# Attention start-up and idle-fill rework: packed initialisation of the gate operand tiles, later mask and PSUM clears, and a new order of value matmuls and warm-up matmuls

A Trainium2 kernel in Tile, reviewed for correctness before it was run.

## The reference

~~~python
import numpy as np
import jax
import jax.numpy as jnp
def _softmax(x, axis=-1):
    return jax.nn.softmax(x, axis=axis)
def _gelu(x):
    return jax.nn.gelu(x, approximate=True)
def _silu(x):
    return jax.nn.silu(x)
def _sigmoid(x):
    return jax.nn.sigmoid(x)
def _layernorm(x, axis=-1, eps=1e-05):
    m = jnp.mean(x, axis=axis, keepdims=True)
    v = jnp.var(x, axis=axis, keepdims=True)
    return (x - m) / jnp.sqrt(v + eps)
def _scatter_add(tgt, idx, src, axis=0):
    return tgt.at[idx].add(src)
def _segment_sum(src, seg, n):
    return jax.ops.segment_sum(src, seg, n)
kernel_name = 'mk_hybrid_d1_jaxref_r8_c45269'
def setup_inputs(seed: int=0):
    np.random.seed(seed)
    _w = jnp.asarray
    def _L0_attn_a_setup():
        import jax, jax.numpy as jnp
        import numpy as np
        import math
        N_HEAD = 16
        DEG = 2
        EPS = 1e-07
        key = jax.random.key(seed)
        k1, k2 = jax.random.split(key)
        B, T, C = (2, 256, 128)
        x = jax.random.normal(k1, (B, T, C), dtype=jnp.float32)
        W = jax.random.normal(k2, (3 * C + N_HEAD, C), dtype=jnp.float32) * (1.0 / math.sqrt(C))
        return {'x': x, 'W': W}
    _L0_attn_a_in = _L0_attn_a_setup()
    def _L0_attn_b_setup():
        import jax, jax.numpy as jnp
        import numpy as np
        HIDDEN = 128
        EXPAND = 1
        INPUT_DIM = HIDDEN * EXPAND
        CONV_K = 4
        NORM_EPS = 1e-05
        def causal_depthwise_conv(x, w):
            B, T, D = x.shape
            K = w.shape[1]
            xp = jnp.pad(x, ((0, 0), (K - 1, 0), (0, 0)))
            out = jnp.zeros_like(x)
            for k in range(K):
                out = out + xp[:, k:k + T, :] * w[:, k]
            return out
        def hgrn_forward(x, Wi, Wf, Wg, conv_i, conv_f, g_norm_weight, Wo):
            B, T, H = x.shape
            i_raw = jnp.einsum('bth,hd->btd', x, Wi)
            f_raw = jnp.einsum('bth,hd->btd', x, Wf)
            g_raw = jnp.einsum('bth,hd->btd', x, Wg)
            i_raw = causal_depthwise_conv(i_raw, conv_i)
            f_raw = causal_depthwise_conv(f_raw, conv_f)
            forget_gate = jax.nn.sigmoid(f_raw)
            i = jax.nn.silu(i_raw) * (1.0 - forget_gate)
            def step(h, fi):
                f_t, i_t = fi
                h = f_t * h + i_t
                return (h, h)
            h0 = jnp.zeros((B, i.shape[-1]), dtype=x.dtype)
            _, o_rec = jax.lax.scan(step, h0, (forget_gate.swapaxes(0, 1), i.swapaxes(0, 1)))
            o_rec = o_rec.swapaxes(0, 1)
            rms = jax.lax.rsqrt(jnp.mean(o_rec * o_rec, axis=-1, keepdims=True) + NORM_EPS)
            o = o_rec * rms * g_norm_weight * jax.nn.silu(g_raw)
            return jnp.einsum('btd,dh->bth', o, Wo)
        key = jax.random.key(seed)
        ks = jax.random.split(key, 8)
        B, T, H, D = (4, 256, HIDDEN, INPUT_DIM)
        s = 1.0 / np.sqrt(H)
        return {'x': jax.random.normal(ks[0], (B, T, H), dtype=jnp.float32), 'Wi': jax.random.normal(ks[1], (H, D), dtype=jnp.float32) * s, 'Wf': jax.random.normal(ks[2], (H, D), dtype=jnp.float32) * s, 'Wg': jax.random.normal(ks[3], (H, D), dtype=jnp.float32) * s, 'conv_i': jax.random.normal(ks[4], (D, CONV_K), dtype=jnp.float32) * 0.5, 'conv_f': jax.random.normal(ks[5], (D, CONV_K), dtype=jnp.float32) * 0.5, 'g_norm_weight': jnp.ones((D,), dtype=jnp.float32), 'Wo': jax.random.normal(ks[6], (D, H), dtype=jnp.float32) / np.sqrt(D)}
    _L0_attn_b_in = _L0_attn_b_setup()
    def _L0_ffn_setup():
        import jax, jax.numpy as jnp
        import numpy as np
        TOP_K = 2
        NUM_EXPERTS = 8
        DIM = 128
        HIDDEN = 352
        BS, SLEN = (2, 128)
        def _grouped_ffn(x, w1, w2, w3, counts):
            num_experts = w1.shape[0]
            ends = jnp.cumsum(counts)
            starts = ends - counts
            t = jnp.arange(x.shape[0])
            out = jnp.zeros((x.shape[0], w2.shape[-1]), x.dtype)
            for e in range(num_experts):
                m = ((t >= starts[e]) & (t < ends[e])).astype(x.dtype)[:, None]
                xe = x * m
                h = jax.nn.silu(xe @ w1[e]) * (xe @ w3[e])
                out = out + h @ w2[e] * m
            return out
        key = jax.random.key(seed)
        k = jax.random.split(key, 5)
        std = 0.02
        return {'x': jax.random.normal(k[0], (BS, SLEN, DIM), jnp.float32), 'gate_w': jax.random.normal(k[1], (NUM_EXPERTS, DIM), jnp.float32) * std, 'expert_bias': jnp.zeros((NUM_EXPERTS,), jnp.float32), 'w1': jax.random.normal(k[2], (NUM_EXPERTS, DIM, HIDDEN), jnp.float32) * std, 'w2': jax.random.normal(k[3], (NUM_EXPERTS, HIDDEN, DIM), jnp.float32) * std, 'w3': jax.random.normal(k[4], (NUM_EXPERTS, DIM, HIDDEN), jnp.float32) * std}
    _L0_ffn_in = _L0_ffn_setup()
    _d = {'L0_attn_a_x': _L0_attn_a_in['x'], 'L0_attn_a_W': _L0_attn_a_in['W'], 'L0_attn_b_Wi': _L0_attn_b_in['Wi'], 'L0_attn_b_Wf': _L0_attn_b_in['Wf'], 'L0_attn_b_Wg': _L0_attn_b_in['Wg'], 'L0_attn_b_conv_i': _L0_attn_b_in['conv_i'], 'L0_attn_b_conv_f': _L0_attn_b_in['conv_f'], 'L0_attn_b_g_norm_weight': _L0_attn_b_in['g_norm_weight'], 'L0_attn_b_Wo': _L0_attn_b_in['Wo'], 'L0_ffn_gate_w': _L0_ffn_in['gate_w'], 'L0_ffn_expert_bias': _L0_ffn_in['expert_bias'], 'L0_ffn_w1': _L0_ffn_in['w1'], 'L0_ffn_w2': _L0_ffn_in['w2'], 'L0_ffn_w3': _L0_ffn_in['w3']}
    _x0 = _d['L0_attn_a_x']
    _d['L0_attn_a_x'] = jax.random.normal(jax.random.fold_in(jax.random.key(seed), 1), (4, 512, 128), dtype=_x0.dtype)
    del _x0
    return _d
def reference(L0_attn_a_x, L0_attn_a_W, L0_attn_b_Wi, L0_attn_b_Wf, L0_attn_b_Wg, L0_attn_b_conv_i, L0_attn_b_conv_f, L0_attn_b_g_norm_weight, L0_attn_b_Wo, L0_ffn_gate_w, L0_ffn_expert_bias, L0_ffn_w1, L0_ffn_w2, L0_ffn_w3):
    def _L0_attn_a_ref(x, W):
        import jax, jax.numpy as jnp
        import numpy as np
        import math
        N_HEAD = 16
        DEG = 2
        EPS = 1e-07
        B, T, C = x.shape
        nh = N_HEAD
        hs = C // nh
        scale = 1.0 / math.sqrt(hs)
        qkvgr = jnp.einsum('btc,oc->bto', x, W)
        q, k, v = (qkvgr[..., :C], qkvgr[..., C:2 * C], qkvgr[..., 2 * C:3 * C])
        log_g = jax.nn.log_sigmoid(qkvgr[..., 3 * C:].astype(jnp.float32))
        log_G = jnp.cumsum(log_g, axis=1).transpose(0, 2, 1)
        def heads(a):
            return a.reshape(B, T, nh, hs).transpose(0, 2, 1, 3)
        Q, K, V = (heads(q), heads(k), heads(v))
        S = jnp.einsum('bhtd,bhsd->bhts', Q, K)
        Tm = DEG * jnp.log(jnp.abs(S) + EPS) + jnp.log(jnp.float32(scale))
        Z = Tm + log_G[..., :, None] - log_G[..., None, :]
        mask = jnp.tril(jnp.ones((T, T), dtype=bool))
        Z = jnp.where(mask, Z, -jnp.inf)
        Z_rowmax = jax.lax.stop_gradient(jnp.max(Z, axis=-1, keepdims=True))
        P = jnp.exp(Z - Z_rowmax)
        norm = jnp.sum(P, axis=-1)
        O = jnp.einsum('bhts,bhsd->bhtd', P, V)
        y = O / norm[..., None]
        return y.transpose(0, 2, 1, 3).reshape(B, T, C)
    def _L0_attn_b_ref(x, Wi, Wf, Wg, conv_i, conv_f, g_norm_weight, Wo):
        import jax, jax.numpy as jnp
        import numpy as np
        HIDDEN = 128
        EXPAND = 1
        INPUT_DIM = HIDDEN * EXPAND
        CONV_K = 4
        NORM_EPS = 1e-05
        def causal_depthwise_conv(x, w):
            B, T, D = x.shape
            K = w.shape[1]
            xp = jnp.pad(x, ((0, 0), (K - 1, 0), (0, 0)))
            out = jnp.zeros_like(x)
            for k in range(K):
                out = out + xp[:, k:k + T, :] * w[:, k]
            return out
        def hgrn_forward(x, Wi, Wf, Wg, conv_i, conv_f, g_norm_weight, Wo):
            B, T, H = x.shape
            i_raw = jnp.einsum('bth,hd->btd', x, Wi)
            f_raw = jnp.einsum('bth,hd->btd', x, Wf)
            g_raw = jnp.einsum('bth,hd->btd', x, Wg)
            i_raw = causal_depthwise_conv(i_raw, conv_i)
            f_raw = causal_depthwise_conv(f_raw, conv_f)
            forget_gate = jax.nn.sigmoid(f_raw)
            i = jax.nn.silu(i_raw) * (1.0 - forget_gate)
            def step(h, fi):
                f_t, i_t = fi
                h = f_t * h + i_t
                return (h, h)
            h0 = jnp.zeros((B, i.shape[-1]), dtype=x.dtype)
            _, o_rec = jax.lax.scan(step, h0, (forget_gate.swapaxes(0, 1), i.swapaxes(0, 1)))
            o_rec = o_rec.swapaxes(0, 1)
            rms = jax.lax.rsqrt(jnp.mean(o_rec * o_rec, axis=-1, keepdims=True) + NORM_EPS)
            o = o_rec * rms * g_norm_weight * jax.nn.silu(g_raw)
            return jnp.einsum('btd,dh->bth', o, Wo)
        return hgrn_forward(x, Wi, Wf, Wg, conv_i, conv_f, g_norm_weight, Wo)
    def _L0_ffn_ref(x, gate_w, expert_bias, w1, w2, w3):
        import jax, jax.numpy as jnp
        import numpy as np
        TOP_K = 2
        NUM_EXPERTS = 8
        DIM = 128
        HIDDEN = 352
        BS, SLEN = (2, 128)
        def _grouped_ffn(x, w1, w2, w3, counts):
            num_experts = w1.shape[0]
            ends = jnp.cumsum(counts)
            starts = ends - counts
            t = jnp.arange(x.shape[0])
            out = jnp.zeros((x.shape[0], w2.shape[-1]), x.dtype)
            for e in range(num_experts):
                m = ((t >= starts[e]) & (t < ends[e])).astype(x.dtype)[:, None]
                xe = x * m
                h = jax.nn.silu(xe @ w1[e]) * (xe @ w3[e])
                out = out + h @ w2[e] * m
            return out
        bs, slen, dim = x.shape
        num_experts = gate_w.shape[0]
        xf = x.reshape(bs * slen, dim)
        scores = jax.nn.softmax((xf @ gate_w.T).astype(jnp.float32), axis=-1)
        _, sel = jax.lax.top_k(scores + expert_bias, TOP_K)
        top_scores = jnp.take_along_axis(scores, sel, axis=1).reshape(-1)
        sel_flat = sel.reshape(-1)
        counts = jnp.zeros((num_experts,), jnp.int32).at[sel_flat].add(1)
        order = jnp.argsort(sel_flat, stable=True)
        top_scores_sorted = top_scores[order]
        token_idx = order // TOP_K
        routed = xf[token_idx] * top_scores_sorted[:, None].astype(xf.dtype)
        routed_out = _grouped_ffn(routed, w1, w2, w3, counts)
        out = jnp.zeros_like(xf).at[token_idx].add(routed_out)
        return out.reshape(bs, slen, dim)
    x = L0_attn_a_x
    x = x + _L0_attn_a_ref(_layernorm(x, axis=-1), L0_attn_a_W)
    x = x + _L0_ffn_ref(_layernorm(x, axis=-1), L0_ffn_gate_w, L0_ffn_expert_bias, L0_ffn_w1, L0_ffn_w2, L0_ffn_w3)
    x = x + _L0_attn_b_ref(_layernorm(x, axis=-1), L0_attn_b_Wi, L0_attn_b_Wf, L0_attn_b_Wg, L0_attn_b_conv_i, L0_attn_b_conv_f, L0_attn_b_g_norm_weight, L0_attn_b_Wo)
    x = x + _L0_ffn_ref(_layernorm(x, axis=-1), L0_ffn_gate_w, L0_ffn_expert_bias, L0_ffn_w1, L0_ffn_w2, L0_ffn_w3)
    return x
_drawn_inputs = setup_inputs
def setup_inputs(seed=0):
    import zlib
    import numpy as np
    out = dict(_drawn_inputs(seed))
    spreads = {'L0_attn_b_g_norm_weight': (1.0, 0.2), 'L0_ffn_expert_bias': (0.0, 0.8)}
    factors = {'L0_ffn_gate_w': 8.0, 'L0_ffn_w1': 8.0, 'L0_ffn_w2': 8.0, 'L0_ffn_w3': 8.0}
    for name, (base, spread) in spreads.items():
        noise = np.random.default_rng([zlib.crc32(name.encode()), seed]).standard_normal(out[name].shape)
        drawn = base * np.exp(spread * noise) if base else spread * noise
        out[name] = jnp.asarray(drawn.astype(out[name].dtype))
    for name, factor in factors.items():
        out[name] = (out[name] * factor).astype(out[name].dtype)
    return out
~~~

## The kernel before

This version passed the check below.

Parts that the change does not touch are left out, as marked.

~~~python
from contextlib import ExitStack
import concourse.bass as bass
import concourse.tile as tile
from concourse import mybir
from concourse.masks import make_identity
from concourse._compat import with_exitstack
FP = mybir.dt.float32
BF = mybir.dt.bfloat16
I32 = mybir.dt.int32
AF = mybir.ActivationFunctionType
ALU = mybir.AluOpType
AX = mybir.AxisListType
PSUM = bass.MemoryType.PSUM
P = 128
LN_EPS = 1e-5
ATT_EPS = 1e-7
RMS_EPS = 1e-5
NEG = -1.0e30
LOW = -3.0e38
ET = mybir.EngineType
@with_exitstack
def kernel_body(
# ... lines 23 to 39 left out
):
    nc = tc.nc
    B, T, C = x.shape
    NB = T // P
    NH = W.shape[0] - 3 * C
    HS = C // NH
    HV = HS + 1
    NG = NH // 4
    NE, _, HID = w1.shape
    CK = conv_i.shape[1]
    FCH = [(f, min(P, HID - f)) for f in range(0, HID, P)]
    f0l = FCH[-1][0]
    HT = B // 2 * NB
    NS = (2 * HT * P + NE * (P - 1)) // P
    assert T == 4 * P and C == P and HS == 8
    const = ctx.enter_context(tc.tile_pool(name="const", bufs=1))
    resid = ctx.enter_context(tc.tile_pool(name="resid", bufs=B))
    lnp = ctx.enter_context(tc.tile_pool(name="ln", bufs=1))
    rp = ctx.enter_context(tc.tile_pool(name="route", bufs=1))
    ps_r = ctx.enter_context(tc.tile_pool(name="ps_r", bufs=3, space=PSUM))
    ps_1 = ctx.enter_context(tc.tile_pool(name="ps_1", bufs=1, space=PSUM))
    wnat = const.tile([P, 4, C], FP, tag="wnat", name="wnat")
    xs = []
    for b in range(B):
        xb = resid.tile([P, NB, C], FP, tag="x", name=f"x0_{b}")
# ... lines 65 to 71 left out
    gnat = const.tile([NE, C], FP, tag="gnat", name="gnat")
    bias8 = const.tile([P, NE], FP, tag="bias8", name="bias8")
    w13 = const.tile([P, NE, 2, HID], FP, tag="w13", name="w13")
    w2s = const.tile([P, NE, len(FCH), C], FP, tag="w2s", name="w2s")
    hw = const.tile([P, 4, C], FP, tag="hw", name="hw")
    cw = const.tile([P, 2, CK], FP, tag="cw", name="cw")
    gn = const.tile([P, 1], FP, tag="gn", name="gn")
    zero = const.tile([P, C], FP, tag="zero", name="zero")
    xg = [tc.dram_tile([NS * P, C], FP, name=f"xg_{q}") for q in range(2)]
    yg = [tc.dram_tile([NS * P, C], FP, name=f"yg_{q}") for q in range(2)]
    def later_loads():
        nc.sync.dma_start(out=gnat, in_=gate_w)
        nc.sync.dma_start(out=bias8, in_=expert_bias.partition_broadcast(P))
        nc.sync.dma_start(out=cw[:, 0, :], in_=conv_i)
        nc.sync.dma_start(out=cw[:, 1, :], in_=conv_f)
        nc.sync.dma_start(out=gn, in_=g_norm.unsqueeze(1))
        for k, w in enumerate((Wi, Wf, Wg, Wo)):
            nc.sync.dma_start(out=hw[:, k, :], in_=w)
        nc.sync.dma_start(out=w13[:, :, 0, :], in_=w1.rearrange("e c f -> c e f"))
        nc.sync.dma_start(out=w13[:, :, 1, :], in_=w3.rearrange("e c f -> c e f"))
        for k, (f0, fn) in enumerate(FCH):
            nc.sync.dma_start(
                out=w2s[:fn, :, k, :], in_=w2[:, f0 : f0 + fn, :].rearrange("e f c -> f e c")
            )
    def clear(q):
        nc.sync.dma_start(
            out=xg[q].rearrange("(n p) c -> p n c", p=P),
            in_=zero.unsqueeze(1).to_broadcast([P, NS, C]),
        )
    ident = const.tile([P, P], FP, tag="ident", name="ident")
    make_identity(nc, ident)
    ones = const.tile([P, P], FP, tag="ones", name="ones")
    nc.gpsimd.memset(ones, 1.0)
    upto = const.tile([P, P], FP, tag="upto", name="upto")
    nc.gpsimd.affine_select(
        out=upto, in_=ones, pattern=[[1, P]], compare_op=ALU.is_ge, fill=0.0,
        base=0, channel_multiplier=-1,
    )
    after = const.tile([P, P], FP, tag="after", name="after")
    nc.gpsimd.affine_select(
        out=after, in_=ones, pattern=[[-1, P]], compare_op=ALU.is_gt, fill=0.0,
        base=0, channel_multiplier=1,
    )
    negm = const.tile([P, P], FP, tag="negm", name="negm")
    nc.vector.tensor_scalar(negm, upto, -NEG, NEG, ALU.mult, ALU.add)
    negm4 = const.tile([P, 4, P], BF, tag="negm4", name="negm4")
    nc.vector.tensor_copy(negm4, negm.unsqueeze(1).to_broadcast([P, 4, P]))
    identb = const.tile([P, P], BF, tag="identb", name="identb")
    nc.vector.tensor_copy(identb, ident)
    mhalf = const.tile([P, 1], FP, tag="mhalf", name="mhalf")
    nc.vector.memset(mhalf, -0.5)
    aeps = const.tile([P, 1], FP, tag="aeps", name="aeps")
    nc.vector.memset(aeps, ATT_EPS)
    upto_b = const.tile([P, P], BF, tag="upto_b", name="upto_b")
    nc.vector.tensor_tensor(upto_b, upto, ident, ALU.subtract)
    ones_b = const.tile([P, P], BF, tag="ones_b", name="ones_b")
    nc.gpsimd.memset(ones_b, 1.0)
    kidx = const.tile([P, HT], FP, tag="kidx", name="kidx")
    jidx = const.tile([P, NS], FP, tag="jidx", name="jidx")
    nc.gpsimd.iota(
        kidx, pattern=[[P, HT]], base=0, channel_multiplier=0,
        allow_small_or_imprecise_dtypes=True,
    )
    nc.gpsimd.iota(
        jidx, pattern=[[1, NS]], base=0, channel_multiplier=0,
        allow_small_or_imprecise_dtypes=True,
    )
    nc.gpsimd.memset(w2s[HID - f0l :, :, len(FCH) - 1, :], 0.0)
    nc.gpsimd.memset(zero, 0.0)
    eidx = const.tile([P, NE], FP, tag="eidx", name="eidx")
    for e in range(NE):
        nc.gpsimd.memset(eidx[:, e : e + 1], float(e - NE))
    END = object()
    def ring(nm):
        return ps_r.tile([P, 2, T], FP, tag="r", name=nm)
    def run(stream):
        for _ in stream:
            pass
    def chain(*streams):
        for s in streams:
            yield from s
    def both(*streams):
        streams = list(streams)
        while streams:
            streams = [s for s in streams if next(s, END) is not END]
            yield
# ... lines 158 to 160 left out
    def normed(xb, dst, nm):
        st = lnp.tile([P, NB, nc.vector.BN_STATS_DIM], FP, tag="st", name=f"st_{nm}", bufs=2)
        mv = lnp.tile([P, NB, nc.vector.BN_AGGR_DIM], FP, tag="mv", name=f"mv_{nm}", bufs=2)
# ... lines 164 to 167 left out
        rs = lnp.tile([P, NB], FP, tag="rs", name=f"rs_{nm}", bufs=2)
        nc.gpsimd.tensor_scalar(rs, mv[:, :, 1], LN_EPS, None, ALU.add)
        nc.gpsimd.tensor_tensor(rs, rs, mhalf[:, 0:1].to_broadcast([P, NB]), ALU.pow)
        yield
        for n in range(NB):
            nc.vector.tensor_scalar(
                dst[:, n, :], xb[:, n, :], mv[:, n, 0:1], rs[:, n : n + 1],
                ALU.subtract, ALU.mult,
            )
        yield
    def turned(dst, xn, nm):
# ... lines 179 to 181 left out
        nc.scalar.copy(dst, ps)
    def busy(ps, n):
        for _ in range(n):
            nc.tensor.matmul(
                ps, ident, ident.unsqueeze(1).to_broadcast([P, ps.shape[1] // P, P]),
                start=True, stop=True,
            )
    gT = const.tile([P, NE], FP, tag="gT", name="gT")
    hsel = const.tile([P, NG], FP, tag="hsel", name="hsel")
    wT = const.tile([P, 4, P], FP, tag="wT", name="wT")
    wfk = const.tile([P, CK, C], FP, tag="wfk", name="wfk")
    def weights():
        pw = ring("pw")
        p4 = pw[:, 0, :].rearrange("p (k c) -> p k c", k=4)
        for k in range(3):
            nc.tensor.transpose(p4[:, k, :], wnat[:, k, :], ident)
        nc.tensor.transpose(p4[:, 3, :NH], wnat[:NH, 3, :], ident[:NH, :NH])
        nc.scalar.copy(wT[:, 0:3, :], p4[:, 0:3, :])
        nc.scalar.copy(wT[:, 3, :NH], p4[:, 3, :NH])
        nc.vector.tensor_reduce(
            hsel, ident.rearrange("p (j g d) -> p g j d", g=NG, d=HS), AX.XY, ALU.add
        )
    def later_weights():
        pw = ring("pw2")
        nc.tensor.transpose(pw[:, 0, 0:NE], gnat, ident[:NE, :NE])
        nc.vector.tensor_copy(gT, pw[:, 0, 0:NE])
        dg = rp.tile([P, CK, C], FP, tag="xn", name="dg")
        nc.gpsimd.tensor_tensor(
            dg, ident.unsqueeze(1).to_broadcast([P, CK, C]),
            cw[:, 1, :].unsqueeze(2).to_broadcast([P, CK, C]), ALU.mult,
        )
        yield
        pc = ring("pc")[:, 0, :]
        nc.tensor.matmul(pc, ones, dg, start=True, stop=True)
        nc.vector.tensor_tensor(
            wfk, pc.rearrange("p (k c) -> p k c", k=CK),
            hw[:, 1, :].unsqueeze(1).to_broadcast([P, CK, C]), ALU.mult,
        )
        yield
    def attention(first_half_done):
        ctx_a = ExitStack()
        ap1 = ctx_a.enter_context(tc.tile_pool(name="a1", bufs=1))
        ap2 = ctx_a.enter_context(tc.tile_pool(name="a2", bufs=2))
        od = ps_1.tile([P, T], FP, tag="od", name="od")
        oo = ps_1.tile([P, T], FP, tag="oo", name="oo")
        spare, oo = oo[:, (NB - 1) * P :], oo[:, 0 : (NB - 1) * P]
        nc.vector.memset(od, 0.0)
        nc.vector.memset(oo, 0.0)
        gst = []
        for k in range(2):
            gs = ap1.tile([P, 4, T], BF, tag=f"gs{k}", name=f"gs{k}")
            gt = ap1.tile([P, 4, T], BF, tag=f"gt{k}", name=f"gt{k}")
            gst.append((gs, gt))
        pairs = [(i, j) for j in range(NB - 1) for i in range(j + 1, NB)]
        NF = NB - 1
        made = {}
        def gates(b):
            xn = ap1.tile([P, NB, C], FP, tag="xn", name=f"xn_a{b}")
            yield from normed(xs[b], xn, f"a{b}")
            xnT = ap1.tile([P, T], FP, tag="xnT", name=f"xnT_{b}")
            turned(xnT, xn, f"a{b}")
            yield
            pr = ring(f"pr_{b}")
            for n in range(NB):
                cols = slice(n * P, (n + 1) * P)
                nc.tensor.matmul(
                    pr[:, 0, n * NH : (n + 1) * NH], xnT[:, cols], wT[:, 3, :NH],
                    start=True, stop=True,
                )
            for n in range(NB):
                cols = slice(n * P, (n + 1) * P)
                nc.tensor.matmul(pr[:, 1, cols], xnT[:, cols], wT[:, 2, :], start=True, stop=True)
            r = pr[:, 0, 0 : NB * NH]
            lq = ap1.tile([P, NB * NH], FP, tag="lq", name=f"lq_{b}")
            rneg = ap1.tile([P, NB * NH], FP, tag="rneg", name=f"rneg_{b}")
            nc.vector.tensor_scalar(lq, r, 0.0, None, ALU.min)
            nc.vector.scalar_tensor_tensor(rneg, lq, 2.0, r, ALU.mult, ALU.subtract)
            nc.scalar.activation(rneg, rneg, AF.Exp)
            nc.scalar.activation(rneg, rneg, AF.Ln, bias=ones[:, 0:1])
            v = ap2.tile([P, NB, NH, HV], FP, tag="v", name=f"v_{b}", bufs=3)
            nc.gpsimd.memset(v[:, :, :, HS:HV], 1.0)
            nc.scalar.copy(
                v.rearrange("p n h w -> p (n h) w")[:, :, 0:HS],
                pr[:, 1, :].rearrange("p (n h d) -> p (n h) d", n=NB, d=HS),
            )
            yield
            nc.vector.tensor_tensor(lq, lq, rneg, ALU.subtract)
            pp = ring(f"pqk_{b}")
            for w in range(2):
                nc.tensor.matmul(pp[:, w, :], wT[:, w, :], xnT, start=True, stop=True)
            qT = ap2.tile([P, T], FP, tag="qT", name=f"qT_{b}", bufs=3)
            nc.scalar.copy(qT, pp[:, 0, :])
            yield
            kf = ap2.tile([P, T], FP, tag="kf", name=f"kf_{b}", bufs=3)
            nc.vector.tensor_copy(kf, pp[:, 1, :])
            yield
            pg = ring(f"pG_{b}")
            n0, n1, n2 = NB * NH, NF * NH, (NF - 1) * NH
            pe = pg[:, 0, 0 : n0 + n1 + n2]
            nc.tensor.matmul(pe[:, 0:n0], upto, lq, start=True, stop=True)
            nc.tensor.matmul(pe[:, n0 : n0 + n1], after, lq[:, 0:n1], start=True, stop=True)
            nc.tensor.matmul(pe[:, n0 + n1 :], ones, lq[:, NH : NH + n2], start=True, stop=True)
            G3 = ap1.tile([P, 3, NB * NH], BF, tag="G3", name=f"G3_{b}")
            rest = ap1.tile([P, NB * NH], FP, tag="rest", name=f"rest_{b}")
# ... lines 286 to 296 left out
            ab = ap2.tile([P, NF * NH + n1 + n2], FP, tag="ab", name=f"ab_{b}", bufs=3)
# ... lines 298 to 302 left out
            GT = ap1.tile([NB * NH, 3, P], BF, tag="GT", name=f"GT_{b}")
            nc.scalar.copy(GT, pt3)
            gd = tc.dram_tile([NB * NH, 3, P], BF, name=f"gd_{b}")
            nc.sync.dma_start(out=gd, in_=GT)
            gs, gt = gst[b % 2]
            other = nc.scalar if b == 0 else nc.sync
            for g in range(NG):
# ... lines 310 to 317 left out
            yb = ap2.tile([P, NB, NH, HV], FP, tag="yb", name=f"yb_{b}", bufs=3)
            o = ap2.tile([P, len(pairs), NH, HV], FP, tag="vo", name=f"vo_{b}", bufs=3)
# ... lines 320 to 322 left out
            for k, (i, j) in enumerate(pairs):
                if i == j + 1:
                    src, by = v[:, j, :, :], NF + j
                else:
                    src, by = o[:, k - 1, :, :], 2 * NF + i - 2
                nc.gpsimd.tensor_tensor(
                    o[:, k, :, :], src, a3[:, by, :].unsqueeze(2).to_broadcast([P, NH, HV]),
                    ALU.mult,
                )
                if k % 2:
# ... lines 333 to 337 left out
        ROUND = (
# ... lines 339 to 342 left out
        AT = {(t, 0): (0, t * P) for t in range(NB)}
        AT.update({(1, 1): (1, 0), (2, 1): (1, P), (3, 1): (1, 2 * P), (3, 3): (1, 3 * P)})
        AT.update({(2, 2): (2, 0), (3, 2): (2, P)})
        def keys(b, g):
            kT = ap2.tile([P, T], FP, tag="kT", name=f"kT_{b}_{g}")
            nc.gpsimd.tensor_scalar(kT, made[b][1], hsel[:, g : g + 1], None, ALU.mult)
            return kT
        def decay(b, g, half, dec):
            gs, gt = gst[b % 2]
            pd = ring(f"pd_{b}_{g}_{half}")
            for k in range(2):
                i = 2 * half + k
                nc.tensor.matmul(pd[:, k, :], identb, negm4, start=True, stop=False)
                for hh in range(4):
                    r, t = slice(32 * g, 32 * g + 6), slice(i * P, (i + 1) * P)
# ... lines 358 to 361 left out
            nc.scalar.activation(
                dec[:, 2 * half : 2 * half + 2, :, :],
                pd.rearrange("p k (h t) -> p k h t", h=4), AF.Exp,
            )
        def scores(b, g, qT, kT, rnd):
# ... lines 367 to 377 left out
            for pair in range(2):
                pa = ap2.tile([P, 2, n], FP, tag=f"p{rnd}{pair}", name=f"p_{b}_{g}_{rnd}_{pair}")
# ... lines 380 to 385 left out
        def faded(pas, rnd, dec):
            for pair, pa in enumerate(pas):
# ... lines 388 to 391 left out
                else:
                    d, e = pa[:, :, 0:P], dec[:, rnd, hs, :]
                nc.gpsimd.tensor_tensor(d, d, e, ALU.mult)
        def values(g, v, o, tiles, jobs):
            for i, j in jobs:
                rnd, c = AT[i, j]
                for hh in range(4):
# ... lines 399 to 401 left out
                    if i == j:
                        nc.tensor.matmul(
                            od[rows, i * P : (i + 1) * P], v[:, i, h, :], p,
                            start=True, stop=True,
                        )
                    else:
                        nc.tensor.matmul(
                            oo[rows, (i - 1) * P : i * P], o[:, pairs.index((i, j)), h, :], p,
                            start=(j == 0), stop=(j == i - 1),
                        )
        def sums(b, g):
            oos = ap2.tile([P, (NB - 1) * P], FP, tag="oos", name=f"oos_{b}_{g}")
            nc.vector.tensor_copy(oos, oo)
            ods = ap2.tile([P, T], FP, tag="ods", name=f"ods_{b}_{g}")
            nc.scalar.copy(ods, od)
            return oos, ods
        def outputs(b, g, ab, yb, oos, ods):
            pt = ring(f"pt_{b}_{g}").rearrange("p k (n c) -> p (k n) c", c=P)
            for i in range(NB - 1):
                nc.tensor.transpose(pt[:, NB + i, :], oos[:, i * P : (i + 1) * P], ident)
            for i in range(NB):
                nc.tensor.transpose(pt[:, i, :], ods[:, i * P : (i + 1) * P], ident)
            pt = pt.rearrange("p n (h w) -> p n h w", h=4)
            yo = ap1.tile([P, NB - 1, 4, HV], FP, tag="yo", name=f"yo_{b}_{g}")
            nc.vector.tensor_tensor(
                yo, pt[:, NB : 2 * NB - 1, :, 0:HV],
                ab[:, 0 : NB - 1, g::NG].unsqueeze(3).to_broadcast([P, NB - 1, 4, HV]),
                ALU.mult,
            )
            nc.vector.tensor_copy(yb[:, 0, g::NG, :], pt[:, 0, :, 0:HV])
            nc.vector.tensor_tensor(yb[:, 1:, g::NG, :], pt[:, 1:NB, :, 0:HV], yo, ALU.add)
        def finish(b, yb):
            rc = ap1.tile([P, NB * NH], FP, tag="rc", name=f"rc_{b}")
            y = yb.rearrange("p n h w -> p (n h) w")
            nc.vector.reciprocal(rc, y[:, :, HS])
            yield
            nc.vector.tensor_tensor(
                y[:, :, 0:HS], y[:, :, 0:HS],
                rc.unsqueeze(2).to_broadcast([P, NB * NH, HS]), ALU.mult,
            )
            yield
            x4 = xs[b].rearrange("p n (h d) -> p (n h) d", d=HS)
            nc.vector.tensor_tensor(x4, x4, y[:, :, 0:HS], ALU.add)
            yield
        steps = [(b, g) for b in range(B) for g in range(NG)]
        NST = len(steps)
        kts, decs, got = {}, {}, {}
        ahead = [gates(b) for b in range(B)]
        ends, second = [], iter(())
        next(ahead[0])
        next(ahead[0])
        for k in range(2):
            nc.vector.memset(gst[k][0], 1.0)
            nc.vector.memset(gst[k][1], -1.0)
        busy(ring("busy_1")[:, 0, :], 2)
        next(ahead[0])
        busy(ring("busy_2")[:, 0, :], 1)
        while 0 not in made:
            next(ahead[0])
        kts[0] = keys(*steps[0])
        later_loads()
        def point(n, k):
            for b, st in enumerate(ahead):
                if NG * (b - 1) - 3 <= n < NG * max(b, 1) and (b < 2 or k % 2):
                    next(st, None)
            if k % 2 == 0:
                for st in ends:
                    next(st, None)
            if n > 2 * NG + 2 or (n, k) == (2 * NG + 2, 3):
                next(second, None)
        def decays(n):
            decs[n] = ap2.tile([P, NB, 4, P], FP, tag="dec", name=f"dec_{n}")
            for half in range(2):
                busy(spare, 2 - half)
                decay(*steps[n], half, decs[n])
        for n in range(NST + 2):
            on, prev = n < NST, 0 <= n - 1 < NST
            b, g = steps[min(n, NST - 1)]
            if n + 1 < NST:
                kts[n + 1] = keys(*steps[n + 1])
            tiles = got[n] = {}
            if on:
                tiles[0] = scores(b, g, made[b][0], kts[n], 0)
                squared(tiles[0])
            if prev:
                vb, vg = steps[n - 1]
                v, o = made[vb][2:4]
                values(vg, v, o, got[n - 1], ((0, 0), (1, 0), (2, 0), (1, 1), (2, 1)))
            point(n, 0)
            if on:
                tiles[1] = scores(b, g, made[b][0], kts[n], 1)
                squared(tiles[1])
                if n == 0:
                    decays(0)
                faded(tiles[0], 0, decs[n])
            if prev:
                values(vg, v, o, got[n - 1], ((3, 0), (3, 1), (2, 2), (3, 2), (3, 3)))
            point(n, 1)
            if on:
                tiles[2] = scores(b, g, made[b][0], kts[n], 2)
            if prev:
                copied = sums(vb, vg)
            if n + 1 < NST:
                decays(n + 1)
            point(n, 2)
            if on:
                squared(tiles[2])
                for r in (1, 2):
                    faded(tiles[r], r, decs[n])
            if n >= 2:
                tb, tg = steps[n - 2]
                outputs(tb, tg, *made[tb][4:6], *last)
                if tg == NG - 1:
                    ends.append(finish(tb, made[tb][5]))
            if prev:
                last = copied
            point(n, 3)
            if n == NG:
                run(later_weights())
                second = first_half_done()
                clear(0)
                clear(1)
        for st in ends:
            run(st)
        run(second)
        ctx_a.close()
    def seqs(q):
        return list(range(q * B // 2, (q + 1) * B // 2))
    dummy = const.tile([P, 1], FP, tag="dummy", name="dummy")
    def route(gen, q, got):
        nm = f"{gen}_{q}"
        xn = rp.tile([P, HT, C], FP, tag="xn", name=f"xn_{nm}")
        bs = seqs(q)
        for k, b in enumerate(bs):
            yield from normed(xs[b], xn[:, k * NB : (k + 1) * NB, :], f"f{nm}_{k}")
        xnT = rp.tile([P, HT, P], FP, tag="xnT", name=f"xnT_{nm}")
        for k in range(len(bs)):
            turned(
                xnT[:, k * NB : (k + 1) * NB, :].rearrange("p n t -> p (n t)"),
                xn[:, k * NB : (k + 1) * NB, :], f"{nm}_{k}",
            )
# ... lines 543 to 546 left out
        def small(tag, dt=FP):
            return rp.tile([P, HT, NE], dt, tag=tag, name=f"{tag}_{nm}")
        def col(tag, dt=FP):
            return rp.tile([P, HT], dt, tag=tag, name=f"{tag}_{nm}")
        def wide(c):
            return c.unsqueeze(2).to_broadcast([P, HT, NE])
        def each(c):
            return c.unsqueeze(1).to_broadcast([P, HT, NE])
        sc, key, hot1, hot2, tmp = (small(t) for t in ("sc", "key", "hot1", "hot2", "tmp"))
        hot = small("hot", BF)
# ... lines 557 to 561 left out
        yield
        nc.vector.tensor_reduce(mx, sc, AX.X, ALU.add)
        nc.vector.reciprocal(mx, mx)
        nc.vector.tensor_tensor(sc, sc, wide(mx), ALU.mult)
        nc.vector.tensor_tensor(key, sc, each(bias8), ALU.add)
        best = col("best")
        for k, h in enumerate((hot1, hot2)):
            if k:
                nc.vector.scalar_tensor_tensor(key, hot1, LOW, key, ALU.mult, ALU.add)
            nc.vector.tensor_reduce(best, key, AX.X, ALU.max)
            nc.vector.tensor_tensor(tmp, key, wide(best), ALU.is_equal)
            nc.vector.tensor_tensor(tmp, tmp, each(eidx), ALU.mult)
            nc.vector.tensor_reduce(best, tmp, AX.X, ALU.min)
            nc.vector.tensor_tensor(h, wide(best), each(eidx), ALU.is_equal)
            yield
        nc.vector.tensor_tensor(hot, hot1, hot2, ALU.add)
        yield
        pp = ring(f"pp_{nm}")[:, 0, 0 : (HT + 1) * NE].rearrange("p (n e) -> p n e", e=NE)
# ... lines 580 to 590 left out
        for k, h in enumerate((hot1, hot2)):
            nc.vector.tensor_tensor(tmp, sc, h, ALU.mult)
            nc.vector.tensor_reduce(mx, tmp, AX.X, ALU.add)
            t = rp.tile([P, HT, C], FP, tag=f"xk{k}", name=f"xk{k}_{nm}")
            nc.vector.tensor_tensor(t, xn, mx.unsqueeze(2).to_broadcast([P, HT, C]), ALU.mult)
            xk.append(t)
            yield
        cmp_ = rp.tile([P, NE, HT], FP, tag="cmp", name=f"cmp_{nm}")
        nc.vector.tensor_tensor(
            cmp_, pp[:, HT, :].unsqueeze(2).to_broadcast([P, NE, HT]),
            kidx.unsqueeze(1).to_broadcast([P, NE, HT]), ALU.is_gt,
        )
        nb = rp.tile([P, NE], FP, tag="nb", name=f"nb_{nm}")
        nc.vector.tensor_reduce(nb, cmp_, AX.X, ALU.add)
        end = rp.tile([P, NE], FP, tag="end", name=f"end_{nm}")
        nc.vector.tensor_tensor_scan(end, ones[:, 0:NE], nb, 0.0, ALU.mult, ALU.add)
        nc.vector.tensor_tensor(nb, end, nb, ALU.subtract)
        place = small("place")
        nc.vector.scalar_tensor_tensor(
            place, each(nb), float(P), pp[:, 0:HT, :], ALU.mult, ALU.add
        )
        slots = []
        for k, h in enumerate((hot1, hot2)):
            nc.vector.tensor_tensor(tmp, place, h, ALU.mult)
            nc.vector.tensor_reduce(mx, tmp, AX.X, ALU.add)
            t = rp.tile([P, HT], I32, tag=f"slot{k}", name=f"slot{k}_{nm}", bufs=2)
            nc.vector.tensor_copy(t, mx)
            slots.append(t)
        yield
        past = rp.tile([P, NS, NE], FP, tag="past", name=f"past_{nm}")
        nc.vector.tensor_tensor(
            past, jidx.unsqueeze(2).to_broadcast([P, NS, NE]),
            end.unsqueeze(1).to_broadcast([P, NS, NE]), ALU.is_ge,
        )
        ex = rp.tile([P, NS], FP, tag="ex", name=f"ex_{nm}")
        nc.vector.tensor_reduce(ex, past, AX.X, ALU.add)
        offs = rp.tile([P, (NS + 1) // 2 * 2, 2], I32, tag="offs", name=f"offs_{nm}", bufs=2)
        nc.vector.memset(offs, 0)
        for k, step in enumerate((2 * HID, len(FCH) * C)):
            nc.vector.tensor_scalar(
                offs[:, 0:NS, k], ex, float(NE - 1), float(step), ALU.min, ALU.mult
            )
        puts = []
        for n in range(HT):
            for k in range(2):
                put = nc.gpsimd.indirect_dma_start(
                    out=xg[q], out_offset=bass.IndirectOffsetOnAxis(
                        ap=slots[k][:, n : n + 1], axis=0),
                    in_=xk[k][:, n, :], in_offset=None,
                )
                nc.gpsimd.memset(dummy, 0.0)
                tc.declare_no_dep(
                    put.ins, group=f"put_{nm}", reason="no two tokens have the same place"
# ... lines 644 to 646 left out
                yield
        got.extend((slots, offs, puts))
    def expert_pools():
        fp1 = ctx.enter_context(tc.tile_pool(name="f1", bufs=1))
        fp2 = ctx.enter_context(tc.tile_pool(name="f2", bufs=2))
        HP = len(FCH) * P
        NHB = 4
        hs_ = []
        for k in range(NHB):
            h = fp1.tile([P, HP], FP, tag=f"h{k}", name=f"h{k}")
            nc.gpsimd.memset(h[:, HID:], 0.0)
            hs_.append(h)
        GR = 4
        loaded = {}
        def load(gen, q, got, u):
            n = min(GR, NS - u * GR)
            t = fp2.tile([P, GR, C], FP, tag="xb", name=f"xb_{gen}_{q}_{u}", bufs=3)
# ... lines 664 to 667 left out
            for put in got[2]:
                tc.add_manual_dep(
# ... lines 670 to 674 left out
        def blocks(gen, q, got, side, ahead=None):
            nm = f"{gen}_{q}"
            slots, offs, puts = got
            w13f = w13.rearrange("p e w f -> p (e w f)")
            w2f = w2s.rearrange("p e k c -> p (e k c)")
            xT, hT, reg, yb = {}, {}, {}, {}
            def turn_x(u):
# ... lines 682 to 685 left out
                t = fp2.tile([P, GR, P], FP, tag="xT", name=f"xT_{nm}_{u}")
# ... lines 687 to 689 left out
            def first(j):
# ... lines 691 to 711 left out
                sl = fp2.tile([P, HID], FP, tag="sl", name=f"sl_{nm}_{j}")
                nc.scalar.activation(sl, ph[:, 0, 0:HID], AF.Silu)
                nc.vector.tensor_tensor(
                    hs_[j % NHB][:, 0:HID], sl, ph[:, 1, 0:HID], ALU.mult
                )
            def turn_h(j):
                pt = ps_1.tile([P, T], FP, tag="od", name=f"pt_{nm}_{j}")[:, 0:HP]
# ... lines 719 to 721 left out
                hT[j] = fp2.tile([P, HP], FP, tag="hT", name=f"hT_{nm}_{j}")
                nc.scalar.copy(hT[j], pt)
            def second(j):
                py = ps_1.tile([P, T], FP, tag="oo", name=f"py_{nm}_{j}")[:, 0:C]
# ... lines 726 to 732 left out
                if n == 0:
                    yb[u] = fp2.tile([P, GR, C], FP, tag="yb", name=f"yb_{nm}_{u}")
# ... lines 735 to 741 left out
            for u in range(2):
                if (gen, q, u) not in loaded:
                    load(gen, q, got, u)
            turn_x(0)
            for j in range(NS + 3):
                if j % GR == 0 and j // GR + 2 < groups:
                    load(gen, q, got, j // GR + 2)
                if j < NS:
                    first(j)
# ... lines 751 to 760 left out
        def combine(gen, q, got, i, store):
            nm = f"{gen}_{q}_{i}"
            slots, b = got[0], seqs(q)[i]
            yk = [
                fp1.tile([P, NB, C], FP, tag=f"yk{k}{i}", name=f"yk{k}_{nm}") for k in range(2)
            ]
            for n in range(NB):
                for k in range(2):
                    c = i * NB + n
                    nc.gpsimd.indirect_dma_start(
                        out=yk[k][:, n, :], out_offset=None, in_=yg[q],
                        in_offset=bass.IndirectOffsetOnAxis(ap=slots[k][:, c : c + 1], axis=0),
# ... lines 773 to 775 left out
            for k in range(2):
                nc.vector.tensor_tensor(xs[b], xs[b], yk[k], ALU.add)
            if store:
                nc.sync.dma_start(out=out[b].rearrange("(n p) c -> p n c", p=P), in_=xs[b])
            yield
        return load, blocks, combine
    def recurrence_pools():
        hp = ctx.enter_context(tc.tile_pool(name="h", bufs=1))
        PAD = CK - 1
        def hgrn(b):
            xn = hp.tile([P, NB, C], FP, tag="xn", name=f"xn_h{b}")
            yield from normed(xs[b], xn, f"h{b}")
            xnT = hp.tile([P, PAD + T], FP, tag="xnT", name=f"xnT_h{b}")
            nc.gpsimd.memset(xnT[:, 0:PAD], 0.0)
            turned(xnT[:, PAD:], xn, f"h{b}")
            yield
# ... lines 792 to 798 left out
            def full(tag):
                return hp.tile([P, T], FP, tag=tag, name=f"{tag}_{b}", bufs=2)
            raw = hp.tile([P, PAD + T], FP, tag="raw", name=f"raw_{b}", bufs=2)
            nc.gpsimd.memset(raw[:, 0:PAD], 0.0)
            nc.scalar.copy(raw[:, PAD:], pf[:, 1, :])
            fg, si, sg, om, o, o2, acc = (
# ... lines 805 to 807 left out
            yield
            nc.gpsimd.tensor_scalar(om, fg, -0.5, 0.5, ALU.mult, ALU.add)
            nc.gpsimd.tensor_scalar(fg, fg, 0.5, 0.5, ALU.mult, ALU.add)
            nc.vector.tensor_scalar(acc, raw[:, 0:T], cw[:, 0, 0:1], None, ALU.mult)
            nc.vector.scalar_tensor_tensor(
                acc, raw[:, 1 : 1 + T], cw[:, 0, 1:2], acc, ALU.mult, ALU.add
            )
            pg = ring(f"pg_{b}")[:, 0, :]
            nc.tensor.matmul(pg, hw[:, 2, :], xnT[:, PAD:], start=True, stop=True)
            yield
            for k in range(2, CK):
                nc.vector.scalar_tensor_tensor(
                    acc, raw[:, k : k + T], cw[:, 0, k : k + 1], acc, ALU.mult, ALU.add
                )
            nc.scalar.activation(sg, pg, AF.Silu)
            yield
            nc.scalar.activation(si, acc, AF.Silu)
            nc.gpsimd.tensor_tensor(si, si, om, ALU.mult)
            yield
            yield
            nc.vector.tensor_tensor_scan(o, fg, si, 0.0, ALU.mult, ALU.add)
            nc.scalar.activation(o2, o, AF.Square)
            yield
            nc.vector.scalar_tensor_tensor(sg, o, gn, sg, ALU.mult, ALU.mult)
            yield
            pss = ring(f"pss_{b}")
# ... lines 834 to 841 left out
            ym = hp.tile([P, NB, C], FP, tag="ym", name=f"ym_{b}", bufs=2)
            nc.scalar.copy(ym, pss[:, 1, :].rearrange("p (n c) -> p n c", c=C))
            rr = hp.tile([P, NB], FP, tag="rr", name=f"rr_{b}", bufs=2)
            nc.vector.tensor_scalar(rr, pss[:, 0, 0:NB], 1.0 / C, RMS_EPS, ALU.mult, ALU.add)
            nc.gpsimd.tensor_tensor(rr, rr, mhalf[:, 0:1].to_broadcast([P, NB]), ALU.pow)
            yield
            yield
            for n in range(NB):
                nc.vector.scalar_tensor_tensor(
                    xs[b][:, n, :], ym[:, n, :], rr[:, n : n + 1], xs[b][:, n, :],
                    ALU.mult, ALU.add,
                )
            yield
        return hgrn
    with tc.manual_schedule():
        nc.scalar.preload_act_table_set("natural_log_exp_and_others")
        gots = {(gen, q): [] for gen in (1, 2) for q in range(2)}
        busy(ring("busy_0")[:, 0, :], 3)
        weights()
        attention(lambda: route(1, 0, gots[1, 0]))
# ... lines 862 to 865 left out
        def then(gen, q, go_on):
            got = gots[gen, q]
            b0, b1 = seqs(q)
            if go_on:
                yield from both(
                    chain(combine(gen, q, got, 0, False), hgrn(b0)),
                    chain(skip(2 * NB), combine(gen, q, got, 1, False), hgrn(b1)),
                )
                yield from route(gen + 1, q, gots[gen + 1, q])
            else:
                yield from combine(gen, q, got, 0, True)
                yield from combine(gen, q, got, 1, True)
        s = route(1, 1, gots[1, 1])
        go(1, 0, s, (1, 1))
# ... lines 880 to 890 left out
_INS = [
# ... lines 892 to 895 left out
_OUTS = [((4, 512, 128), "float32")]
def kernel(**inputs):
# ... lines 898 to 904 left out
    for name in _INS:
        a = _np.ascontiguousarray(inputs[name])
        arrays[f"in_{name}_dram"] = a
        args.append(nc.dram_tensor(f"in_{name}_dram", a.shape, _mybir.dt.from_np(a.dtype), kind="ExternalInput").ap())
    for i, (shape, dtype) in enumerate(_OUTS):
        dt = _mybir.dt.from_np(_np.dtype(dtype))
        args.append(nc.dram_tensor(f"out_{i}_dram", shape, dt, kind="ExternalOutput").ap())
    with _tile.TileContext(nc) as tc:
        kernel_body(tc, *args)
    r = _run(nc, [arrays], core_ids=[0])
    got = tuple(r.results[0][f"out_{i}_dram"] for i in range(len(_OUTS)))
    return got[0]
~~~

## The change

The change shortens the start of the attention phase and keeps TensorE busier inside its loop. The bf16 gate tiles `gs` and `gt` are cleared through an fp32 view, so each memset writes half as many elements. The second pair is cleared on GpSimd only when sequence 1 needs it, and the mask and PSUM clears move behind the first layernorm. In the main loop the warm-up matmuls move from the decay step to just before the PSUM evacuation, and the two diagonal value jobs (2,2) and (3,3) are issued later.

~~~diff
--- before.py
+++ after.py
@@ -112,11 +112,9 @@
         out=after, in_=ones, pattern=[[-1, P]], compare_op=ALU.is_gt, fill=0.0,
         base=0, channel_multiplier=1,
     )
     negm = const.tile([P, P], FP, tag="negm", name="negm")
-    nc.vector.tensor_scalar(negm, upto, -NEG, NEG, ALU.mult, ALU.add)
     negm4 = const.tile([P, 4, P], BF, tag="negm4", name="negm4")
-    nc.vector.tensor_copy(negm4, negm.unsqueeze(1).to_broadcast([P, 4, P]))
     identb = const.tile([P, P], BF, tag="identb", name="identb")
     nc.vector.tensor_copy(identb, ident)
     mhalf = const.tile([P, 1], FP, tag="mhalf", name="mhalf")
     nc.vector.memset(mhalf, -0.5)
@@ -224,21 +222,25 @@
         ap2 = ctx_a.enter_context(tc.tile_pool(name="a2", bufs=2))
         od = ps_1.tile([P, T], FP, tag="od", name="od")
         oo = ps_1.tile([P, T], FP, tag="oo", name="oo")
         spare, oo = oo[:, (NB - 1) * P :], oo[:, 0 : (NB - 1) * P]
-        nc.vector.memset(od, 0.0)
-        nc.vector.memset(oo, 0.0)
         gst = []
         for k in range(2):
             gs = ap1.tile([P, 4, T], BF, tag=f"gs{k}", name=f"gs{k}")
             gt = ap1.tile([P, 4, T], BF, tag=f"gt{k}", name=f"gt{k}")
             gst.append((gs, gt))
+        def clear_gst(k, eng):
+            for t, w in zip(gst[k], (1.0019378662109375, -1.0019378662109375)):
+                eng.memset(t.rearrange("p j t -> p (j t)").bitcast(FP), w)
+        clear_gst(0, nc.vector)
         pairs = [(i, j) for j in range(NB - 1) for i in range(j + 1, NB)]
         NF = NB - 1
         made = {}
         def gates(b):
             xn = ap1.tile([P, NB, C], FP, tag="xn", name=f"xn_a{b}")
             yield from normed(xs[b], xn, f"a{b}")
+            if b == 1:
+                clear_gst(1, nc.gpsimd)
             xnT = ap1.tile([P, T], FP, tag="xnT", name=f"xnT_{b}")
             turned(xnT, xn, f"a{b}")
             yield
             pr = ring(f"pr_{b}")
@@ -449,11 +451,12 @@
         ahead = [gates(b) for b in range(B)]
         ends, second = [], iter(())
         next(ahead[0])
         next(ahead[0])
-        for k in range(2):
-            nc.vector.memset(gst[k][0], 1.0)
-            nc.vector.memset(gst[k][1], -1.0)
+        nc.vector.memset(od, 0.0)
+        nc.vector.memset(oo, 0.0)
+        nc.vector.tensor_scalar(negm, upto, -NEG, NEG, ALU.mult, ALU.add)
+        nc.vector.tensor_copy(negm4, negm.unsqueeze(1).to_broadcast([P, 4, P]))
         busy(ring("busy_1")[:, 0, :], 2)
         next(ahead[0])
         busy(ring("busy_2")[:, 0, :], 1)
         while 0 not in made:
@@ -471,9 +474,8 @@
                 next(second, None)
         def decays(n):
             decs[n] = ap2.tile([P, NB, 4, P], FP, tag="dec", name=f"dec_{n}")
             for half in range(2):
-                busy(spare, 2 - half)
                 decay(*steps[n], half, decs[n])
         for n in range(NST + 2):
             on, prev = n < NST, 0 <= n - 1 < NST
             b, g = steps[min(n, NST - 1)]
@@ -494,13 +496,15 @@
                 if n == 0:
                     decays(0)
                 faded(tiles[0], 0, decs[n])
             if prev:
-                values(vg, v, o, got[n - 1], ((3, 0), (3, 1), (2, 2), (3, 2), (3, 3)))
+                values(vg, v, o, got[n - 1], ((3, 0), (3, 1), (3, 2)))
             point(n, 1)
             if on:
                 tiles[2] = scores(b, g, made[b][0], kts[n], 2)
             if prev:
+                values(vg, v, o, got[n - 1], ((2, 2), (3, 3)))
+                busy(spare, 2)
                 copied = sums(vb, vg)
             if n + 1 < NST:
                 decays(n + 1)
             point(n, 2)
~~~

## The check

The check is the build for the chip, then a run in the instruction-level simulator with its race detector on. The run must end, and the outputs must be finite and agree with the reference within bounds. The ways it can end:

A. it passes
B. a data race: two accesses to the same memory (SBUF, PSUM or DRAM) that nothing orders, a PSUM bank conflict among them
C. a semaphore race: a wait that different increments can meet, or an increment or clear that is not ordered with a wait and can change what the wait sees
D. deadlock or hang: instructions wait on each other for ever, whether the build finds the cycle, the simulator stops, or the run times out
E. NaN or inf turns up in an output or on the way
F. wrong values: finite, but they differ from the reference by more than the check allows
G. a read of memory that was never written or still holds another tile's data, or an access out of bounds
H. the build refuses the kernel: no space, an operand or instruction that the hardware rules do not allow, or a check of the builder such as low-precision accumulation
I. the chip stops the program with an error

## The review, before the run

**Packed constants in `clear_gst` (least trust).** The memset writes fp32 words over pairs of bf16 elements, using `(1.0019378662109375, -1.0019378662109375)`.
- A bf16 1.0 is 0x3F80. The pair 0x3F803F80 has mantissa 0x3F80 = 16256, and 16256/2^23 = 0.0019378662109375. The first constant is exact, so `gs` is all 1.0.
- A bf16 -1.0 is 0xBF80, so the needed word is 0xBF80BF80. Its mantissa is 0xBF80 = 49024, which gives -1.005844116.
- The second constant only flips the top sign bit, giving 0xBF803F80. The high half is -1.0 and the low half is +1.0.
- Every even column of `gt` therefore holds +1.0 where the old `nc.vector.memset(gst[k][1], -1.0)` put -1.0.

**Who reads it.** `decay` contracts six rows, `slice(32 * g, 32 * g + 6)`: three bf16 parts of G against constants on each side. The DMA fills the G rows. The constant rows come only from this memset and persist over all sequences that use the pair. The row layout is in lines not shown. The constants 1 and -1 imply D[s,t] = G_t - G_s plus `negm4`. At even t it becomes G_t + G_s.

**Magnitude.**
- `lq` is log-sigmoid of roughly N(0,1), with mean about -0.806 and deviation about 0.52. The cumulative sum is local to a 128-row block.
- At t = 126, G_t is about -102 ± 6. The largest surviving D is at s = 0, about -103.
- fp32 exp reaches exactly zero near -104. There are 4 × 16 × 4 = 256 (sequence, head, block) cases, and several even t per block lie near this limit. Many complete diagonal rows are therefore zero.
- In block 0 nothing else contributes: `yb[:, 0, g::NG, :]` is a copy of the diagonal result. Later blocks add a term scaled by `ab`, which appears to be exp(G_t) and underflows as well.
- `finish` then runs `nc.vector.reciprocal(rc, y[:, :, HS])` on a zero norm, giving inf. The next multiply is 0 · inf = NaN, and it is added to `xs[b]`.
- If the hidden rows store -G or a centred G, the wrong sign drives D to about +100 or more, and exp overflows. That is also non-finite.
- Rows that do not underflow are finite but weighted by exp(G_s) instead of exp(-G_s), so they are wrong too.

**PSUM bank of `oo` and `spare`.** They share a bank, and `busy(spare, 2)` uses start=True, which clears the bank's written-bits (the Trainium skill, "PSUM — Partial Sum Buffer").
- The new call comes after (3,2), the last accumulating job. Groups 1, 2 and 3 are complete, so no later matmul accumulates on cleared bits.
- Data survives a bit clear, and `sums` reads it afterwards. The old code already read columns whose bits a later start had cleared, such as (1,0) after (2,0).
- The DVE copy of `oo` and the PE write to `spare` are in one tile and one bank, so Tile orders them. Safe.

**Value job order.** (3,0), (3,1), (3,2) keep their order. (2,2) and (3,3) write `od` as single start/stop groups, and both still precede `sums`. All tiles of `got[n - 1]` were faded in the previous trip. Safe.

**Later clears.** `od`, `oo` and `negm4` are written before the first `values` and before `decays(0)`. The gates generator does not touch them in its first two steps. The rows that `values` leaves unwritten are still zeroed. Safe.

**`gst[1]` clear.** It runs in `gates(1)`, ahead of that sequence's gate DMAs and of the first decay with b = 1. Sequence 3 reuses the pair without clearing, as before. Safe.

**Bitcast shape.** [P, 4·T] bf16 becomes [P, 2·T] fp32, an even count at an aligned tile start. Legal for both engines.

**Slots and semaphores.** No ring tile is added or dropped, apart from the removed `busy` calls, which used `spare`. No new wait cycle appears.

Chances: A 2%, B 2%, C 1%, D 1%, E 76%, F 14%, G 2%, H 2%, I 0%.

Forecast: E.

## The result

The version produced NaN or inf.

~~~text
NonfiniteError: rc_0_1259 has 3496 nonfinite elements, 5.33447265625%
~~~

## The repair

A later version passed the same check. Against the failing version:

~~~diff
--- before.py
+++ after.py
@@ -223,19 +223,19 @@
         od = ps_1.tile([P, T], FP, tag="od", name="od")
         oo = ps_1.tile([P, T], FP, tag="oo", name="oo")
         spare, oo = oo[:, (NB - 1) * P :], oo[:, 0 : (NB - 1) * P]
         gst = []
         for k in range(2):
             gs = ap1.tile([P, 4, T], BF, tag=f"gs{k}", name=f"gs{k}")
             gt = ap1.tile([P, 4, T], BF, tag=f"gt{k}", name=f"gt{k}")
             gst.append((gs, gt))
         def clear_gst(k, eng):
-            for t, w in zip(gst[k], (1.0019378662109375, -1.0019378662109375)):
+            for t, w in zip(gst[k], (1.0019378662109375, -1.0058441162109375)):
                 eng.memset(t.rearrange("p j t -> p (j t)").bitcast(FP), w)
         clear_gst(0, nc.vector)
         pairs = [(i, j) for j in range(NB - 1) for i in range(j + 1, NB)]
         NF = NB - 1
         made = {}
         def gates(b):
             xn = ap1.tile([P, NB, C], FP, tag="xn", name=f"xn_a{b}")
             yield from normed(xs[b], xn, f"a{b}")
             if b == 1:
~~~

## Why

The fault is the second constant in `clear_gst`: `for t, w in zip(gst[k], (1.0019378662109375, -1.0019378662109375)):`. The loop writes bf16 tiles through `.bitcast(FP)`, so each fp32 word must carry two copies of one bf16 value.

For `gs`, 1.0019378662109375 is the word 0x3F803F80, which is two copies of bf16 1.0. For `gt` the word has to be 0xBF80BF80. Negating the first constant flips only the top sign bit and gives 0xBF803F80. The high half is -1.0 and the low half is +1.0. Every even column of `gt` thus holds +1.0 in the rows that the memset supplies.

`decay` contracts six rows, `slice(32 * g, 32 * g + 6)`, and passes the result to `AF.Exp`. With the tile names and the old values 1.0 and -1.0, the exponent should be G_t - G_s under the mask. At even t it becomes G_t + G_s, which is at most about G_t. The parts of `decay` that would confirm this layout are left out, but the run fits it.

**How the message arises.** `rc` is [128, 64], which is 8192 elements. The message counts 3496 as 5.33447265625%, so its total is 65536 = 8192 · 8. The view `rc.unsqueeze(2).to_broadcast([P, NB * NH, HS])` in `finish` has exactly that size. The count therefore means 437 bad reciprocals, each read eight times by the multiply after `nc.vector.reciprocal(rc, y[:, :, HS])`.

437 over 64 (block, head) pairs is about 6.8 per 128 rows. If only even rows fail, that is t from about 114 on. The mean of log-sigmoid of N(0,1) is about -0.806, so G_t there is about -93. A norm below about 2.9e-39, or exp(-88.7), has a reciprocal beyond the fp32 range. The estimate agrees roughly with the count; the squared scores and the sum over keys, which raise the norm by a few units in the exponent, are not worked out here.

The message names `rc`, not `dec` or `yb`, so the norms were probably finite and tiny or zero. An overflow in `exp` would more likely have been reported earlier.

**The repair.** It changes that one constant to -1.0058441162109375. This is 0xBF80BF80: the low 16 bits are 49024, and 49024 / 2^23 = 0.0058441162109375. `gt` again holds -1.0 everywhere, as the old `nc.vector.memset(gst[k][1], -1.0)` left it. This cures the cause: the exponents are right again, and nothing masks or clamps the reciprocal.

The failing version's other changes remain in the version that passed. The later clears of `od`, `oo` and `negm4`, the GpSimd clear of the second pair, the new order of value jobs and the moved `busy(spare, 2)` have nothing to do with the failure.

**Not settled.** The run does not print which rows failed, so the even parity is inferred. It does not show whether the norms were exactly zero or only subnormal. It stopped at sequence 0, so the wrong finite values in other even rows were not compared with the reference.

## On a chip

Yes: the memset writes the same bits on a chip, and the Trainium skill, "VectorE: DVE Perf Modes", places the first of two packed bf16 elements in the low half of the word, so even columns would get +1.0 there too. Attention weights would be wrong in even rows with no error raised, and rows with a tiny norm would probably give inf. This rests on the code's arithmetic and that page; no chip run is shown.

## The review in hindsight

The forecast was right, and the deciding step was to expand both fp32 constants into their 16-bit halves: "The second constant only flips the top sign bit, giving 0xBF803F80." The review then carried the wrong sign through G_t + G_s to `rc`, the tile that the tool named.

One part of the arithmetic was too narrow. The review set the limit where "fp32 exp reaches exactly zero near -104" and concluded that "Many complete diagonal rows are therefore zero". An exact zero is not needed: `nc.vector.reciprocal` already overflows for a norm below about 2.9e-39, near exp(-88.7). Its own figures (mean -0.806, deviation 0.52 per step) put only one or two even rows per block and head below -104. The run shows about 6.8, which fits the earlier limit. The letter does not change, but the margin for E against F was wider than the review worked out.

The alternative branch, in which `exp` overflows, is made unlikely by the tool naming `rc` first.

## What to carry to other kernels

When a narrow tile is filled through a wider bitcast, write the constant as a bit pattern and check each half. Negating the wide float flips only the top sign bit, so a packed pair of -1.0 is not the negative of a packed pair of +1.0. Follow a sign error in an exponent to the next reciprocal: in fp32 a norm below about 2.9e-39 is enough for inf, well before it reaches zero. When a tool's element count does not fit the tile, compare it with the broadcast view that an instruction reads.
